# GNN layer: edge tiles narrowed from 128 to 125 edges, with chunk, buffer and view sizes re-derived

A Trainium2 kernel in raw Bass, reviewed for correctness before it was run.

## The reference

~~~python
import numpy as np
import jax
import jax.numpy as jnp
def _softmax(x, axis=-1):
    return jax.nn.softmax(x, axis=axis)
def _gelu(x):
    return jax.nn.gelu(x, approximate=True)
def _silu(x):
    return jax.nn.silu(x)
def _sigmoid(x):
    return jax.nn.sigmoid(x)
def _layernorm(x, axis=-1, eps=1e-05):
    m = jnp.mean(x, axis=axis, keepdims=True)
    v = jnp.var(x, axis=axis, keepdims=True)
    return (x - m) / jnp.sqrt(v + eps)
def _scatter_add(tgt, idx, src, axis=0):
    return tgt.at[idx].add(src)
def _segment_sum(src, seg, n):
    return jax.ops.segment_sum(src, seg, n)
kernel_name = 'mk_gnn_preln_d1_gnn_r8_18fdc4'
def setup_inputs(seed: int=0):
    np.random.seed(seed)
    _w = jnp.asarray
    def _rec_inputs():
        import jax
        import jax.numpy as jnp
        _gk = jax.random.key(seed)
        x = -8.776e-05 + 1 * jax.random.normal(jax.random.fold_in(_gk, 1), (12500, 128), jnp.float32)
        src = jax.random.randint(jax.random.fold_in(_gk, 2), (400000,), 0, 12500, jnp.int32)
        dst = jnp.minimum((12500 * jax.random.uniform(jax.random.fold_in(_gk, 3), (400000,)) ** 2.0).astype(jnp.int32), 99999)
        _o = jnp.argsort(dst, stable=True)
        src = src[_o]
        dst = dst[_o]
        edge_attr_64 = 0.000167468 + 1.0002 * jax.random.normal(jax.random.fold_in(_gk, 11), (400000, 64), jnp.float32)
        return (x, src, dst, edge_attr_64)
    x, src, dst, edge_attr_64 = _rec_inputs()
    def _L0_gnn_setup():
        import jax, jax.numpy as jnp
        import numpy as np
        N_NODES = 5000
        N_EDGES = 80000
        ATOM_DIM = 128
        BOND_DIM = 64
        HIDDEN = 128
        key = jax.random.key(seed)
        ks = jax.random.split(key, 11)
        x = jax.random.normal(ks[0], (N_NODES, ATOM_DIM), dtype=jnp.float32)
        edge_index = jax.random.randint(ks[1], (2, N_EDGES), 0, N_NODES, dtype=jnp.int64)
        edge_attr = jax.random.normal(ks[2], (N_EDGES, BOND_DIM), dtype=jnp.float32)
        s1 = 1.0 / np.sqrt(ATOM_DIM + BOND_DIM)
        s2 = 1.0 / np.sqrt(HIDDEN)
        s3 = 1.0 / np.sqrt(ATOM_DIM + HIDDEN)
        msg_w1 = jax.random.uniform(ks[3], (ATOM_DIM + BOND_DIM, HIDDEN), minval=-s1, maxval=s1, dtype=jnp.float32)
        msg_b1 = jax.random.uniform(ks[4], (HIDDEN,), minval=-s1, maxval=s1, dtype=jnp.float32)
        msg_w2 = jax.random.uniform(ks[5], (HIDDEN, HIDDEN), minval=-s2, maxval=s2, dtype=jnp.float32)
        msg_b2 = jax.random.uniform(ks[6], (HIDDEN,), minval=-s2, maxval=s2, dtype=jnp.float32)
        upd_w1 = jax.random.uniform(ks[7], (ATOM_DIM + HIDDEN, HIDDEN), minval=-s3, maxval=s3, dtype=jnp.float32)
        upd_b1 = jax.random.uniform(ks[8], (HIDDEN,), minval=-s3, maxval=s3, dtype=jnp.float32)
        upd_w2 = jax.random.uniform(ks[9], (HIDDEN, HIDDEN), minval=-s2, maxval=s2, dtype=jnp.float32)
        upd_b2 = jax.random.uniform(ks[10], (HIDDEN,), minval=-s2, maxval=s2, dtype=jnp.float32)
        return {'x': x, 'edge_index': edge_index, 'edge_attr': edge_attr, 'msg_w1': msg_w1, 'msg_b1': msg_b1, 'msg_w2': msg_w2, 'msg_b2': msg_b2, 'upd_w1': upd_w1, 'upd_b1': upd_b1, 'upd_w2': upd_w2, 'upd_b2': upd_b2}
    _L0_gnn_all = _L0_gnn_setup()
    _L0_gnn_in = {k: v for k, v in _L0_gnn_all.items() if k in ('msg_w1', 'msg_b1', 'msg_w2', 'msg_b2', 'upd_w1', 'upd_b1', 'upd_w2', 'upd_b2')}
    del _L0_gnn_all
    return {'x': x, 'src': src, 'dst': dst, 'edge_attr_64': edge_attr_64, 'L0_gnn_msg_w1': _L0_gnn_in['msg_w1'], 'L0_gnn_msg_b1': _L0_gnn_in['msg_b1'], 'L0_gnn_msg_w2': _L0_gnn_in['msg_w2'], 'L0_gnn_msg_b2': _L0_gnn_in['msg_b2'], 'L0_gnn_upd_w1': _L0_gnn_in['upd_w1'], 'L0_gnn_upd_b1': _L0_gnn_in['upd_b1'], 'L0_gnn_upd_w2': _L0_gnn_in['upd_w2'], 'L0_gnn_upd_b2': _L0_gnn_in['upd_b2']}
def reference(x, src, dst, edge_attr_64, L0_gnn_msg_w1, L0_gnn_msg_b1, L0_gnn_msg_w2, L0_gnn_msg_b2, L0_gnn_upd_w1, L0_gnn_upd_b1, L0_gnn_upd_w2, L0_gnn_upd_b2):
    import jax
    import jax.numpy as jnp
    def _L0_gnn_ref(x, edge_index, edge_attr, msg_w1, msg_b1, msg_w2, msg_b2, upd_w1, upd_b1, upd_w2, upd_b2):
        import jax, jax.numpy as jnp
        import numpy as np
        N_NODES = 5000
        N_EDGES = 80000
        ATOM_DIM = 128
        BOND_DIM = 64
        HIDDEN = 128
        row, col = (edge_index[0], edge_index[1])
        m_in = jnp.concatenate([x[row], edge_attr], axis=1)
        h = jax.nn.relu(m_in @ msg_w1 + msg_b1)
        messages = h @ msg_w2 + msg_b2
        aggregated = jax.ops.segment_sum(messages, col, num_segments=x.shape[0])
        u_in = jnp.concatenate([x, aggregated], axis=1)
        u = jax.nn.relu(u_in @ upd_w1 + upd_b1)
        updated_x = u @ upd_w2 + upd_b2
        return updated_x
    edge_index = jnp.stack([src, dst])
    h = jnp.maximum(_layernorm(x, axis=-1), 0.0)
    x = x + _L0_gnn_ref(h, edge_index, edge_attr_64, L0_gnn_msg_w1, L0_gnn_msg_b1, L0_gnn_msg_w2, L0_gnn_msg_b2, L0_gnn_upd_w1, L0_gnn_upd_b1, L0_gnn_upd_w2, L0_gnn_upd_b2)
    return x
_drawn_inputs = setup_inputs
def setup_inputs(seed=0):
    import zlib
    import numpy as np
    out = dict(_drawn_inputs(seed))
    spreads = {}
    factors = {'L0_gnn_upd_b1': 5.842}
    for name, (base, spread) in spreads.items():
        noise = np.random.default_rng([zlib.crc32(name.encode()), seed]).standard_normal(out[name].shape)
        drawn = base * np.exp(spread * noise) if base else spread * noise
        out[name] = jnp.asarray(drawn.astype(out[name].dtype))
    for name, factor in factors.items():
        out[name] = (out[name] * factor).astype(out[name].dtype)
    return out
~~~

## The kernel before

This version passed the check below.

Parts that the change does not touch are left out, as marked.

~~~python
from contextlib import ExitStack
import concourse.bass as bass
from concourse import mybir
F32 = mybir.dt.float32
I32 = mybir.dt.int32
ALU = mybir.AluOpType
ACT = mybir.ActivationFunctionType
AX_X = mybir.AxisListType.X
P = 128
UNROLL = 5
TILES = 5
CHUNK = TILES * P
WINDOW = 128
WIDE = 256
EARLY = 15
ROWS = 4
EPS = 1e-5
BACK = [1, 2, 2, 2, 2, 2]
BACK_AFTER_SIX = [2, 2, 2, 2, 2, 2]
PAIR = 2 * UNROLL + 1
CREDIT = 6
def after(step, back=0):
    return step + (CREDIT + 1 - back)
def gnn_layer(nc, x, src, dst_rows, dst_cols, attr, w_src, w_attr, b_msg1, w_msg2_t, b_msg2, w_node, w_agg, b_upd1,
              w_upd2, b_upd2, out):
    N, D = x.shape
    CHUNKS, K_ATTR, _ = attr.shape
    BODIES = (CHUNKS - EARLY) // UNROLL
    NP = N // (ROWS * UNROLL * 5)
    J = N // NP
    GROUPS = J // ROWS
    GBODIES = GROUPS // UNROLL
    BLOCK = UNROLL * ROWS
    WINDOWS = -(-N // WIDE)
    PADDED = max(WINDOWS * WIDE, N - 1 + WINDOW)
    CP = dst_rows.shape[0]
    CUT = [(0, NP // 16 * 16), (NP // 16 * 16, NP)]
    assert D == P and CHUNKS % UNROLL == 0 and EARLY % UNROLL == 0 and 2 * EARLY + GROUPS < BODIES and CP * UNROLL == CHUNKS
    assert GROUPS % UNROLL == 0 and GBODIES > 3 and NP <= P and NP * J == N
    table = nc.dram_tensor("table", (N, D), F32, kind="Internal").ap()
    ranges = nc.dram_tensor("ranges", (2, CHUNKS), F32, kind="Internal").ap()
# ... lines 42 to 44 left out
    with ExitStack() as ctx:
        def sb(name, shape, dt=F32):
            return ctx.enter_context(nc.sbuf_tensor(name, shape, dt))
        def ps(name, shape):
            return ctx.enter_context(nc.psum_tensor(name, shape, F32))
        def sem(name):
            return ctx.enter_context(nc.semaphore(name))
# ... lines 52 to 56 left out
        w_upd2_sb = sb("w_upd2_sb", [D, D])
        b_msg1_bc = sb("b_msg1_bc", [P, D])
        b_upd2_bc = sb("b_upd2_bc", [P, D])
        b_msg2_col = sb("b_msg2_col", [D, 1])
        b_upd1_col = sb("b_upd1_col", [D, 1])
        b_msg2_rep = sb("b_msg2_rep", [D, P])
        w_both = w_msg2_t_sb
        bias_both = b_msg2_rep
        identity = sb("identity", [P, P])
        eps = sb("eps", [P, 1])
        x_all = sb("x_all", [NP, J, D])
        update = sb("update", [P, PADDED])
        dst_rel = sb("dst_rel", [P, CHUNKS, TILES])
        dst_sb = dst_rel[:, :, :].bitcast(I32)
        bounds = sb("bounds", [CP, 3, UNROLL])
        base_bc = sb("base_bc", [P, CHUNKS])
        span_max = sb("span_max", [1, 1])
        span_int = sb("span_int", [1, 1], I32)
        rel = sb("rel", [P, TILES])
        index = sb("index", [P, UNROLL, TILES], I32)
        rows = sb("rows", [P, UNROLL, TILES, D])
        attr_space = sb("attr_space", [2 * K_ATTR, UNROLL * CHUNK])
        attrs = attr_space[0:K_ATTR, :].rearrange("f (k e) -> f k e", k=UNROLL)
        attrs_early = attr_space[K_ATTR:2 * K_ATTR, 0:CHUNK]
        span_row = attr_space[K_ATTR:K_ATTR + 1, CHUNK:CHUNK + CHUNKS]
        base_row = attr_space[K_ATTR:K_ATTR + 1, CHUNK + CHUNKS:CHUNK + 2 * CHUNKS].bitcast(I32)
        hidden = sb("hidden", [P, UNROLL, TILES * D])
        space = sb("space", [P, UNROLL * ROWS * D])
        mask = space[:, 0:2 * TILES * WINDOW].rearrange("p (k t w) -> p k t w", k=2, t=TILES)
        mask_wide = space[:, 0:TILES * WIDE].rearrange("p (t w) -> p t w", t=TILES)
        h_early_t = space[:, 2 * CHUNK:3 * CHUNK]
        h_early = space[:, 3 * CHUNK:4 * CHUNK].rearrange("p (t d) -> p t d", t=TILES)
        dst_chunks = attr_space[0:CP, :].bitcast(I32).rearrange("p (k f) -> p k f", k=UNROLL)
        part_space = sb("part_space", [P, 3 * WINDOW])
        part = part_space[:, 0:2 * WINDOW].rearrange("p (k w) -> p k w", k=2)
        mask_sum = part_space[:, 2 * WINDOW:3 * WINDOW]
        part_wide = part_space[:, 0:WIDE]
        index_early = sb("index_early", [P, EARLY, TILES], I32)
        early = sb("early", [P, EARLY, TILES, D])
        stats_early = sb("stats_early", [P, TILES, 6])
        sum_early = sb("sum_early", [P, TILES])
        gap_early = sb("gap_early", [P, TILES])
        squares_early = sb("squares_early", [P, TILES])
        rstd_early = sb("rstd_early", [P, TILES])
        shift_early = sb("shift_early", [P, TILES])
        stats = part_space[0:NP, 0:BLOCK * 6].rearrange("p (b q) -> p b q", q=6)
        mean_sum = sb("mean_sum", [NP, BLOCK])
        mean_gap = sb("mean_gap", [NP, BLOCK])
        squares = sb("squares", [NP, BLOCK])
        rstd = sb("rstd", [NP, J])
        shift = sb("shift", [NP, J])
        table_out = space[0:NP, :].rearrange("p (k r d) -> p k r d", k=UNROLL, r=ROWS)
        iota_sb = space[:, 0:WIDE]
        h = rows[0:NP, :, 0:ROWS, :]
        h_t = hidden[:, :, 0:ROWS * NP]
        u = h_t
        pre = ps("pre", [P, 2, 1024])
# ... lines 114 to 187 left out
        W_LOADS = [(w_src_sb[:, :], w_src), (w_node_sb[:, :], w_node), (b_msg1_bc[:, :], b_msg1.to_broadcast([P, D])),
                   (b_upd1_col[:, :], b_upd1)]
        W_LATE = [(w_msg2_t_sb[:, :], w_msg2_t), (b_msg2_col[:, :], b_msg2), (w_agg_sb[:, :], w_agg),
# ... lines 191 to 194 left out
        def _(sp):
            sp.dma_start(index_early[:, :, :], src[0:EARLY].rearrange("c p t -> p c t")).then_inc(index_early_loaded, 16)
            for k in range(UNROLL):
                j = k * ROWS
                sp.dma_start(x_all[0:CUT[0][1], j:j + ROWS, :], x_rows[0:CUT[0][1], j:j + ROWS, :]).then_inc(x_loaded[k], 16)
            sp.wait_ge(w_loaded, 16 * len(W_LOADS))
            for b, loaded in enumerate(x_block_loaded, 1):
# ... lines 202 to 211 left out
            def store_table(i):
                for k in range(UNROLL):
                    g = i * UNROLL + k
                    sp.wait_ge(table_made, after(g))
                    for p, q in CUT:
                        sp.dma_start(table_rows[p:q, bass.ds(g * ROWS, ROWS), :], table_out[p:q, k])\
                            .then_inc(table_stored[k], 16)
            store_table(0)
            for p, q in CUT:
                sp.dma_start(dst_chunks[p:q], dst_rows[p:q]).then_inc(dst_loaded, 16)
            store_table(1)
            sp.dma_start(dst_sb, dst_cols).then_inc(cols_loaded, 16)
            with sp.Fori(2, GBODIES) as i:
                store_table(i)
            sp.wait_ge(bounds_made, 2 * UNROLL + 1)
            sp.dma_start(ranges[0].rearrange("(p k) -> p k", k=UNROLL), bounds[:, 0, :]).then_inc(ranges_stored, 16)
            sp.dma_start(ranges[1].rearrange("(p k) -> p k", k=UNROLL), bounds[:, 2, :]).then_inc(ranges_stored, 16)
            sp.wait_ge(ranges_stored, 32)
            sp.dma_start(base_bc[:, :], ranges[0:1, :].to_broadcast([P, CHUNKS])).then_inc(base_loaded, 16)
            sp.dma_start(span_row, ranges[1:2, :]).then_inc(base_loaded, 16)
            def load_chunks(i, n, back, first=False):
                for k in range(UNROLL):
                    c = i * UNROLL + (k + EARLY)
                    sp.wait_ge(summed, after(n + k, back))
                    if not first:
                        load_index(i, k)
                    sp.dma_start(attrs[:, k, :], attr[bass.ds(c, 1)].rearrange("a f e -> f (a e)"))\
                        .then_inc(attr_loaded[k], 16)
            def load_pair(i, first=False):
                load_chunks(i * 2, i * PAIR, UNROLL, first)
                sp.wait_ge(summed, after(i * PAIR, UNROLL + 1))
                sp.dma_start(attrs_early, attr[bass.ds(i, 1)].rearrange("a f e -> f (a e)")).then_inc(attr_early_loaded, 16)
                load_chunks(i * 2 + 1, i * PAIR + (UNROLL + 1), UNROLL + 1)
            load_pair(0, first=True)
# ... lines 246 to 249 left out
            def store(g, groups):
                sp.wait_ge(o_made, after(g + groups - 1))
                for p, q in CUT:
                    sp.dma_start(out_rows[p:q, bass.ds(g * ROWS, groups * ROWS), :],
                                 x_all[p:q, bass.ds(g * ROWS, groups * ROWS), :]).then_inc(out_stored, 16)
            with sp.Fori(0, GBODIES - 1) as i:
                store(i * UNROLL, UNROLL)
            LAST = [4, 1]
            for n, groups in enumerate(LAST):
                store(GROUPS - UNROLL + sum(LAST[:n]), groups)
            sp.wait_ge(out_stored, 16 * len(CUT) * (GBODIES - 1 + len(LAST)))
        @block.gpsimd
        def _(pool):
            pool.memset(identity[:, :], 1.0).then_inc(pool_turns, 1)
            pool.wait_ge(pool_turns, 1)
            pool.affine_select(out=identity[:, :], in_=identity[:, :], compare_op=ALU.is_equal, fill=0.0, base=0,
                               pattern=[[-1, P]], channel_multiplier=1).then_inc(consts_made, 1)
            pool.memset(eps[:, :], EPS).then_inc(consts_made, 1)
            pool.iota(iota_sb, pattern=[[1, WIDE]], base=0, channel_multiplier=0,
                      allow_small_or_imprecise_dtypes=True).then_inc(iota_made, 1)
            pool.wait_ge(index_early_loaded, 16)
            for c in range(EARLY):
                for t in range(TILES):
                    pool.indirect_dma_start(early[:, c, t, :], None, x, bass.IndirectOffsetOnAxis(index_early[:, c, t:t + 1], 0))\
                        .then_inc(gathered_early, 16)
            for k in range(UNROLL):
                pool.wait_ge(table_stored[k], 16 * len(CUT) * GBODIES)
            with pool.Fori(0, BODIES) as i:
                for k in range(UNROLL):
                    pool.wait_ge(index_loaded[k], i * 16 + 16)
                    pool.sem_inc(pool_turns, 1)
                    for t in range(TILES):
                        pool.indirect_dma_start(rows[:, k, t, :], None, table,
                                                bass.IndirectOffsetOnAxis(index[:, k, t:t + 1], 0))\
                            .then_inc(gathered[k], 16)
        @block.tensor
        def _(pe):
            pe.wait_ge(w_loaded, 16 * len(W_LOADS))
            pe.wait_ge(consts_made, 2)
            def turn_h(g, k):
                pe.wait_ge(h_made, after(g))
                pe.wait_ge(h_t_made, after(g, BACK[k]))
                for r in range(ROWS):
                    last = pe.transpose(pre[:, k % 2, r * NP:(r + 1) * NP], h[:, k, r, :], identity[0:NP, 0:NP])
                last.then_inc(h_turned, 1)
            def node_products(g, k):
                pe.wait_ge(h_t_made, after(g))
                pe.wait_ge(table_made, after(g, BACK[k]))
                for r in range(ROWS):
                    last = pe.matmul(seg[0:NP, k % 2, r * D:(r + 1) * D], h_t[:, k, r * NP:(r + 1) * NP],
                                     w_src_sb[:, :], start=True, stop=True)
                last.then_inc(table_ready, 1)
                pe.wait_ge(update_made, after(g, BACK[k]))
                pe.matmul(pre[:, k % 2, 512:512 + ROWS * NP], w_node_sb[:, :], h_t[:, k, :],
                          start=True, stop=True).then_inc(update_ready, 1)
            def node_groups(i, last):
                for k in range(UNROLL):
                    if not last or k + 1 < UNROLL:
# ... lines 308 to 310 left out
            with pe.Fori(0, GBODIES - 1) as i:
                node_groups(i, False)
            node_groups(GBODIES - 1, True)
            pe.wait_ge(w_late_loaded, 16 * len(W_LATE))
            pe.wait_ge(b_rep_made, 1)
            pe.matmul(spare[:, 0:D], w_msg2_t_sb[:, :], w_agg_sb[:, :], start=True, stop=True)
            pe.matmul(spare[:, D:2 * D], b_msg2_rep[:, :], w_agg_sb[:, :], start=True, stop=True).then_inc(prod_ready, 1)
            def attr_products(i, n, k, back):
                pe.wait_ge(attr_loaded[k], i * 16 + 16)
                pe.wait_ge(summed, after(n + k, back[k]))
                for t in range(TILES):
                    last = pe.matmul(pre[:, k % 2, t * D:(t + 1) * D], attrs[:, k, t * P:(t + 1) * P],
                                     w_attr_sb[0:K_ATTR, :], start=True, stop=True)
                last.then_inc(pre_ready, 1)
            def early_products(i, n):
                pe.wait_ge(attr_early_loaded, i * 16 + 16)
                pe.wait_ge(early_moved, i + 1)
                pe.wait_ge(summed, after(n + UNROLL, 2))
                for t in range(TILES):
                    pe.matmul(pre[:, UNROLL % 2, t * D:(t + 1) * D], attrs_early[:, t * P:(t + 1) * P],
                              w_attr_sb[K_ATTR:, :], start=True, stop=False)
                    last = pe.matmul(pre[:, UNROLL % 2, t * D:(t + 1) * D], h_early_t[:, t * P:(t + 1) * P],
                                     w_src_sb[:, :], start=False, stop=True)
                last.then_inc(pre_ready, 1)
            def turn_early(i, n):
                pe.wait_ge(early_normal, i + 1)
                pe.wait_ge(summed, after(n + 3))
                for t in range(TILES):
                    last = pe.transpose(pre[:, 1, t * P:(t + 1) * P], h_early[:, t, :], identity[:, :])
                last.then_inc(early_turned, 1)
            def hidden_slot(k):
                return k if k < UNROLL else 2
            def hidden_sums(n, k):
                pe.wait_ge(masks_made, n + (k + 1))
                pe.wait_ge(relued, n + (k + 1))
                pe.wait_ge(part_copied, after(n + k, 1))
                for t in range(TILES):
                    last = pe.matmul(seg[:, 0, 0:WINDOW], hidden[:, hidden_slot(k), t * D:(t + 1) * D],
                                     mask[:, k % 2, t, :], start=(t == 0), stop=(t == TILES - 1))
                last.then_inc(hidden_summed, 1)
            def update_sums(n, k):
                pe.wait_ge(part_copied, after(n + k))
                pe.wait_ge(mask_sums_made, after(n + k))
                pe.wait_ge(accumulated, after(n + k, 1))
                pe.matmul(seg[:, 1, 0:WINDOW], w_both[:, :], part[:, k % 2, :], start=True, stop=False)
                pe.matmul(seg[:, 1, 0:WINDOW], bias_both[:, :], mask_sum, start=False, stop=True).then_inc(seg_ready, 1)
            def wide_sums(n, k):
                with pe.Fori(0, WINDOWS) as w:
                    pe.wait_ge(relued, n + (k + 1))
                    pe.wait_ge(wide_masks, (n + k) * WINDOWS + w + 1)
                    for t in range(TILES):
                        last = pe.matmul(seg[:, 0, 0:WIDE], hidden[:, hidden_slot(k), t * D:(t + 1) * D],
                                         mask_wide[:, t, :], start=(t == 0), stop=(t == TILES - 1))
                    last.then_inc(wide_summed, 1)
                    for t in range(TILES):
                        pe.matmul(seg[:, 1, 0:WIDE], bias_both[:, :], mask_wide[:, t, :], start=(t == 0), stop=False)
                    pe.wait_ge(wide_copied, (n + k) * WINDOWS + w + 1)
                    pe.matmul(seg[:, 1, 0:WIDE], w_both[:, :], part_wide, start=False, stop=True)\
                        .then_inc(wide_ready, 1)
            def edge_steps(i, n, wide, back=BACK, early=None):
                steps = UNROLL if early is None else UNROLL + 1
                for k in range(steps):
                    if k < UNROLL:
                        attr_products(i, n, k, back)
                    else:
                        early_products(early, n)
                    if early is not None and k == 4:
                        turn_early(early, n)
                    if wide:
# ... lines 380 to 403 left out
            with pe.Fori(0, GBODIES) as i:
                for k in range(UNROLL):
# ... lines 406 to 408 left out
                    for r in range(ROWS):
                        last = pe.matmul(bank[k][0:NP, r * D:(r + 1) * D], u[:, k, r * NP:(r + 1) * NP], w_upd2_sb[:, :],
                                         start=True, stop=True)
                    last.then_inc(o_ready, 1)
        @block.scalar
        def _(act):
            for k in range(UNROLL):
                j = k * ROWS
                act.dma_start(x_all[CUT[1][0]:NP, j:j + ROWS, :], x_rows[CUT[1][0]:NP, j:j + ROWS, :]).then_inc(x_loaded[k], 16)
            for tile, source in W_LOADS:
                act.dma_start(tile, source).then_inc(w_loaded, 16)
            for credited in (h_made, u_relued, update_made, update_ready, h_turned, hidden_summed, seg_ready, o_ready):
                act.sem_inc(credited, CREDIT)
            act.wait_ge(consts_made, 2)
            act.activation(rstd_early[:, 0:1], eps[:, :], ACT.Sqrt)
            def deviation(i):
                act.wait_ge(stats_made, i + 1)
                act.sem_inc(act_turns, 1)
                j = i * BLOCK
                act.activation(rstd[:, bass.ds(j, BLOCK)], squares[:, :], ACT.Sqrt,
                               scale=1.0 / D, bias=eps[0:NP, :]).then_inc(deviation_made, 1)
            def normalise(g, k):
                act.wait_ge(h_turned, after(g, UNROLL))
                act.sem_inc(act_turns, 1)
                for r in range(ROWS):
                    j = g * ROWS + r
                    last = act.activation(h[:, k, r, :], x_all[:, bass.ds(j, 1), :].rearrange("p a d -> p (a d)"),
                                          ACT.Relu, scale=rstd[:, bass.ds(j, 1)], bias=shift[:, bass.ds(j, 1)])
                last.then_inc(h_made, 1)
            def update_out(g, k):
                act.wait_ge(update_ready, after(g))
                act.sem_inc(act_turns, 1)
                act.activation(update[:, 0:N].rearrange("f (p j) -> f j p", j=J)[:, bass.ds(g * ROWS, ROWS), :],
                               pre[:, k % 2, 512:512 + ROWS * NP].rearrange("f (r p) -> f r p", r=ROWS), ACT.Identity,
                               bias=b_upd1_col[:, :]).then_inc(update_made, 1)
            def node_groups(i, last):
                for k in range(UNROLL):
                    if not last or k + 2 < UNROLL:
# ... lines 447 to 458 left out
            with act.Fori(0, GBODIES - 1) as i:
                node_groups(i, False)
            node_groups(GBODIES - 1, True)
            def relu_hidden(n, k):
                slot = k if k < UNROLL else 2
                act.wait_ge(summed, after(n + k))
                act.activation(hidden[:, slot, :], hidden[:, slot, :], ACT.Relu).then_inc(relued, 1)
            def early_h(i, k):
                if k == 2:
                    act.wait_ge(early_squares, i + 1)
                    act.activation(rstd_early[:, :], squares_early[:, :], ACT.Sqrt, scale=1.0 / D, bias=eps[:, :])\
                        .then_inc(early_deviation, 1)
                if k == 3:
                    act.wait_ge(early_scales, i + 1)
                    act.sem_inc(act_turns, 1)
                    for t in range(TILES):
                        last = act.activation(h_early[:, t, :], early[:, bass.ds(i, 1), t, :].rearrange("p a d -> p (a d)"),
                                              ACT.Relu, scale=rstd_early[:, t:t + 1], bias=shift_early[:, t:t + 1])
                    last.then_inc(early_normal, 1)
            with act.Fori(0, EARLY) as i:
                for k in range(UNROLL + 1):
                    relu_hidden(i * PAIR, k)
# ... lines 481 to 488 left out
            with act.Fori(0, GBODIES) as i:
                for k in range(UNROLL):
# ... lines 491 to 493 left out
                    act.activation(u[:, k].rearrange("f (r p) -> f r p", r=ROWS),
                                   update[:, 0:N].rearrange("f (p j) -> f j p", j=J)[:, bass.ds(g * ROWS, ROWS), :],
                                   ACT.Relu).then_inc(u_relued, 1)
        @block.vector
        def _(dve):
            for credited in (summed, mask_sums_made, part_copied, accumulated, h_t_made, table_made, o_made):
                dve.sem_inc(credited, CREDIT)
            dve.wait_ge(iota_made, 1)
            dve.tensor_copy(iota, iota_sb).then_inc(iota_moved, 1)
            dve.memset(update[:, N:PADDED], 0.0)
            def bound(piece):
# ... lines 505 to 507 left out
            def join_bounds():
                dve.wait_ge(bounds_made, 2 * UNROLL)
                dve.tensor_tensor(bounds[:, 2, :], bounds[:, 1, :], bounds[:, 0, :], ALU.subtract).then_inc(bounds_made, 1)
            def statistics(i, k):
                for r in range(ROWS):
                    j = (i * UNROLL + k) * ROWS + r
                    last = dve.bn_stats(stats[:, k * ROWS + r, :],
                                        x_all[:, bass.ds(j, 1), :].rearrange("p a d -> p (a d)"))
                last.then_inc(stats_taken, 1)
            def join_statistics(i):
                dve.wait_ge(stats_taken, i * UNROLL + UNROLL)
                _, mean_e, squares_e, _, mean_o, squares_o = (stats[:, :, q] for q in range(6))
                dve.tensor_tensor(mean_sum[:, :], mean_e, mean_o, ALU.add).then_inc(halves_joined, 1)
                dve.tensor_tensor(mean_gap[:, :], mean_e, mean_o, ALU.subtract).then_inc(halves_joined, 1)
                dve.tensor_tensor(squares[:, :], squares_e, squares_o, ALU.add).then_inc(halves_joined, 1)
                dve.wait_ge(halves_joined, i * 4 + 3)
                dve.tensor_tensor(mean_gap[:, :], mean_gap[:, :], mean_gap[:, :], ALU.mult).then_inc(halves_joined, 1)
# ... lines 525 to 534 left out
            def h_t_out(g, k):
                dve.wait_ge(h_turned, after(g))
                dve.wait_ge(update_ready, after(g, UNROLL))
                dve.tensor_copy(h_t[:, k, :], pre[:, k % 2, 0:ROWS * NP]).then_inc(h_t_made, 1)
            def table_rows_out(i, k, first):
                if not first:
                    dve.wait_ge(table_stored[k], i * (16 * len(CUT)))
                dve.wait_ge(table_ready, i * UNROLL + (k + 1))
                dve.tensor_tensor(table_out[:, k], seg[0:NP, k % 2, :].rearrange("p (r d) -> p r d", r=ROWS),
                                  b_msg1_bc[0:NP, :].unsqueeze(1).to_broadcast([NP, ROWS, D]), ALU.add)\
                    .then_inc(table_made, 1)
            def node_groups(i, more, first=False, pieces=()):
                between = {0: (1, 3), 1: (1, 4), 2: (2, 0), 3: (2, 1), 4: (2, 2)}
                for k in range(UNROLL):
# ... lines 549 to 551 left out
                    if more >= ahead:
                        if first and k == 2:
                            dve.wait_ge(x_block_loaded[1], 16 * len(CUT))
                        statistics(i + ahead, group)
                        if k == 1:
# ... lines 557 to 562 left out
            for k in range(UNROLL):
                dve.wait_ge(x_loaded[k], 16 * len(CUT))
                statistics(0, k)
            join_statistics(0)
            scales(0)
            h_t_out(0, 0)
            dve.wait_ge(x_block_loaded[0], 16 * len(CUT))
            for k in range(3):
                statistics(1, k)
            dve.wait_ge(w_loaded, 16 * len(W_LOADS))
            node_groups(0, 2, first=True)
            dve.wait_ge(x_block_loaded[2], 16 * len(CUT))
            with dve.Fori(1, GBODIES - 2) as i:
                node_groups(i, 2)
            dve.wait_ge(dst_loaded, 16 * len(CUT))
            node_groups(GBODIES - 2, 1, pieces=[[], [], [0], [1], [2]])
            node_groups(GBODIES - 1, 0, pieces=[[3, 4], [5, 6], [7, 8], [9], []])
            join_bounds()
            dve.wait_ge(w_late_loaded, 16 * len(W_LATE))
            dve.tensor_copy(b_msg2_rep[:, :], b_msg2_col[:, 0:1].to_broadcast([D, P])).then_inc(b_rep_made, 1)
            dve.wait_ge(base_loaded, 32)
            dve.tensor_copy(base_row, base_bc[K_ATTR:K_ATTR + 1, :]).then_inc(dve_step, 1)
            dve.tensor_reduce(span_max[:, :], span_row, AX_X, ALU.max).then_inc(dve_step, 1)
            dve.wait_ge(dve_step, 2)
            dve.tensor_copy(span_int[:, :], span_max[:, :]).then_inc(span_known, 1)
            dve.wait_ge(cols_loaded, 16)
            dve.tensor_tensor(dst_rel[:, :, :], dst_sb,
                              base_bc[:, :].unsqueeze(2).to_broadcast([P, CHUNKS, TILES]), ALU.subtract)\
                .then_inc(dve_step, 1)
            def sum_rows(i, n, k):
                dve.wait_ge(pre_ready, n + (k + 1))
                if k < UNROLL:
                    dve.wait_ge(gathered[k], i * (16 * TILES) + 16 * TILES)
                    dve.tensor_tensor(hidden[:, k, :], pre[:, k % 2, 0:TILES * D],
                                      rows[:, k].rearrange("p t d -> p (t d)"), ALU.add).then_inc(summed, 1)
                else:
                    dve.tensor_tensor(hidden[:, 2, :].rearrange("p (t d) -> p t d", t=TILES),
                                      pre[:, k % 2, 0:TILES * D].rearrange("p (t d) -> p t d", t=TILES),
                                      b_msg1_bc[:, :].unsqueeze(1).to_broadcast([P, TILES, D]), ALU.add)\
                        .then_inc(summed, 1)
            def early_rows(i, k):
                if k == 0:
                    for t in range(TILES):
                        last = dve.bn_stats(stats_early[:, t, :], early[:, bass.ds(i, 1), t, :].rearrange("p a d -> p (a d)"))
                    last.then_inc(early_stats, 1)
                if k == 1:
                    dve.wait_ge(early_stats, i + 1)
                    _, mean_e, squares_e, _, mean_o, squares_o = (stats_early[:, :, q] for q in range(6))
                    dve.tensor_tensor(sum_early[:, :], mean_e, mean_o, ALU.add).then_inc(early_joined, 1)
                    dve.tensor_tensor(gap_early[:, :], mean_e, mean_o, ALU.subtract).then_inc(early_joined, 1)
                    dve.tensor_tensor(squares_early[:, :], squares_e, squares_o, ALU.add).then_inc(early_joined, 1)
                    dve.wait_ge(early_joined, i * 4 + 3)
                    dve.tensor_tensor(gap_early[:, :], gap_early[:, :], gap_early[:, :], ALU.mult).then_inc(early_joined, 1)
                    dve.wait_ge(early_joined, i * 4 + 4)
                    dve.scalar_tensor_tensor(squares_early[:, :], gap_early[:, :], D / 4.0, squares_early[:, :],
                                             ALU.mult, ALU.add).then_inc(early_squares, 1)
                if k == 2:
                    dve.wait_ge(early_deviation, i + 1)
                    dve.reciprocal(rstd_early[:, :], rstd_early[:, :]).then_inc(early_rstd, 1)
                    dve.wait_ge(early_rstd, i + 1)
                    dve.scalar_tensor_tensor(shift_early[:, :], sum_early[:, :], -0.5, rstd_early[:, :],
                                             ALU.mult, ALU.mult).then_inc(early_scales, 1)
                if k == 4:
                    dve.wait_ge(early_turned, i + 1)
                    dve.tensor_copy(h_early_t, pre[:, 1, 0:TILES * P]).then_inc(early_moved, 1)
            def make_masks(c, n, k, back):
                dve.wait_ge(hidden_summed, after(n + k, back[k]))
                dve.wait_ge(mask_sums_made, after(n + k, back[k]))
                dve.tensor_tensor(mask[:, k % 2], iota[:, 0:WINDOW].unsqueeze(1).to_broadcast([P, TILES, WINDOW]),
                                  dst_rel[:, bass.ds(c, 1), :].rearrange("p a t -> p (a t)").unsqueeze(2)
                                  .to_broadcast([P, TILES, WINDOW]), ALU.is_equal).then_inc(masks_made, 1)
            def sum_masks(n, k):
                dve.wait_ge(masks_made, n + (k + 1))
                dve.wait_ge(seg_ready, after(n + k, 1))
                dve.tensor_reduce(mask_sum, mask[:, k % 2].rearrange("p t w -> p w t"), AX_X, ALU.add)\
                    .then_inc(mask_sums_made, 1)
            def copy_sums(n, k, back):
                dve.wait_ge(hidden_summed, after(n + k))
                dve.wait_ge(seg_ready, after(n + k, back[k]))
                dve.tensor_copy(part[:, k % 2, :], seg[:, 0, 0:WINDOW]).then_inc(part_copied, 1)
            def accumulate(c, n, k):
                base = dve.value_load(base_row[0:1, bass.ds(c, 1)], min_val=0, max_val=N - 1)
                dve.wait_ge(seg_ready, after(n + k))
                dve.wait_ge(accumulated, after(n + k, 1))
                columns = update[:, bass.ds(base, WINDOW)]
                dve.tensor_tensor(columns, seg[:, 1, 0:WINDOW], columns, ALU.add).then_inc(accumulated, 1)
            def accumulate_wide(c, n, k):
                dve.tensor_scalar(rel[:, :], dst_rel[:, bass.ds(c, 1), :].rearrange("p a t -> p (a t)"),
                                  base_bc[:, bass.ds(c, 1)], None, ALU.add).then_inc(rel_made, 1)
                with dve.Fori(0, WINDOWS) as w:
                    m = (n + k) * WINDOWS + w
                    dve.wait_ge(rel_made, m + n + (k + 1))
                    dve.tensor_tensor(mask_wide, iota.unsqueeze(1).to_broadcast([P, TILES, WIDE]),
                                      rel[:, :].unsqueeze(2).to_broadcast([P, TILES, WIDE]), ALU.is_equal)\
                        .then_inc(wide_masks, 1)
                    dve.wait_ge(wide_masks, m + 1)
                    dve.tensor_scalar(rel[:, :], rel[:, :], -float(WIDE), None, ALU.add).then_inc(rel_made, 1)
                    dve.wait_ge(wide_summed, m + 1)
                    dve.tensor_copy(part_wide, seg[:, 0, 0:WIDE]).then_inc(wide_copied, 1)
                    dve.wait_ge(wide_ready, m + 1)
                    columns = update[:, bass.ds(w * WIDE, WIDE)]
                    dve.tensor_tensor(columns, seg[:, 1, 0:WIDE], columns, ALU.add).then_inc(wide_added, 1)
                    dve.wait_ge(wide_added, m + 1)
            def edge_steps(i, n, wide, back=BACK, early=None):
                steps = UNROLL if early is None else UNROLL + 1
                def chunk(k):
# ... lines 669 to 702 left out
            dve.tensor_copy(w_both[:, :], spare[:, 0:D]).then_inc(both_made, 1)
            dve.tensor_copy(bias_both[:, :], spare[:, D:2 * D]).then_inc(both_made, 1)
            dve.wait_ge(update_made, after(GROUPS - 1))
            dve.wait_ge(span_known, 1)
            dve.wait_ge(iota_moved, 1)
            dve.wait_ge(dve_step, 3)
            for k in range(UNROLL):
                dve.wait_ge(table_stored[k], 16 * len(CUT) * GBODIES)
            dve.wait_ge(gathered_early, 16 * EARLY * TILES)
            span = dve.value_load(span_int[0:1, 0:1], min_val=0, max_val=N)
            with dve.If(span < WINDOW):
# ... lines 714 to 725 left out
def kernel(x, src, dst, edge_attr_64, L0_gnn_msg_w1, L0_gnn_msg_b1, L0_gnn_msg_w2, L0_gnn_msg_b2, L0_gnn_upd_w1,
# ... lines 727 to 729 left out
    from concourse.bass_utils import run_bass_kernel_spmd
    x, src, dst, attr = (np.asarray(a) for a in (x, src, dst, edge_attr_64))
    w1, b1, w2, b2 = (np.asarray(a) for a in (L0_gnn_msg_w1, L0_gnn_msg_b1, L0_gnn_msg_w2, L0_gnn_msg_b2))
    u1, ub1, u2, ub2 = (np.asarray(a) for a in (L0_gnn_upd_w1, L0_gnn_upd_b1, L0_gnn_upd_w2, L0_gnn_upd_b2))
    n, d = x.shape
    e, k_attr = attr.shape
    chunks = e // CHUNK
    arrays = {
        "x": x,
        "src": src.reshape(chunks, TILES, P).transpose(0, 2, 1),
        "dst_rows": dst.reshape(chunks // UNROLL, UNROLL, CHUNK),
        "dst_cols": dst.reshape(chunks, TILES, P).transpose(2, 0, 1),
        "attr": attr.reshape(chunks, CHUNK, k_attr).transpose(0, 2, 1),
        "w_src": w1[:d], "w_attr": w1[d:], "b_msg1": b1.reshape(1, d), "w_msg2_t": w2.T, "b_msg2": b2.reshape(d, 1),
        "w_node": u1[:d], "w_agg": u1[d:], "b_upd1": ub1.reshape(d, 1), "w_upd2": u2, "b_upd2": ub2.reshape(1, d),
    }
    nc = bacc.Bacc("TRN2", target_bir_lowering=False, num_devices=1)
    arrays = {"in_" + name: np.ascontiguousarray(a) for name, a in arrays.items()}
    args = {name[3:]: nc.dram_tensor(name, a.shape, mybir.dt.from_np(a.dtype), kind="ExternalInput").ap()
            for name, a in arrays.items()}
    out = nc.dram_tensor("out", (n, d), F32, kind="ExternalOutput").ap()
# ... lines 751 to 753 left out
~~~

## The change

The change cuts the 400000 edges into tiles of 125 instead of 128, so that a chunk is 625 edges and there are 640 chunks. The per-chunk bounds then fill all 128 partitions (`CP` = 128). Edge-side tensors, gathers, matmul operands and masks shrink to `EDGES` partitions, while feature-side tiles keep 128. The early path still normalises gathered rows of `x`, transposes them and multiplies them by `w_src`, now with 125-column blocks packed into `h_early_t`.

~~~diff
--- before.py
+++ after.py
@@ -6,11 +6,12 @@
 ALU = mybir.AluOpType
 ACT = mybir.ActivationFunctionType
 AX_X = mybir.AxisListType.X
 P = 128
+EDGES = 125
 UNROLL = 5
 TILES = 5
-CHUNK = TILES * P
+CHUNK = TILES * EDGES
 WINDOW = 128
 WIDE = 256
 EARLY = 15
 ROWS = 4
@@ -65,41 +66,41 @@
         identity = sb("identity", [P, P])
         eps = sb("eps", [P, 1])
         x_all = sb("x_all", [NP, J, D])
         update = sb("update", [P, PADDED])
-        dst_rel = sb("dst_rel", [P, CHUNKS, TILES])
+        dst_rel = sb("dst_rel", [EDGES, CHUNKS, TILES])
         dst_sb = dst_rel[:, :, :].bitcast(I32)
         bounds = sb("bounds", [CP, 3, UNROLL])
         base_bc = sb("base_bc", [P, CHUNKS])
         span_max = sb("span_max", [1, 1])
         span_int = sb("span_int", [1, 1], I32)
-        rel = sb("rel", [P, TILES])
-        index = sb("index", [P, UNROLL, TILES], I32)
+        rel = sb("rel", [EDGES, TILES])
+        index = sb("index", [EDGES, UNROLL, TILES], I32)
         rows = sb("rows", [P, UNROLL, TILES, D])
         attr_space = sb("attr_space", [2 * K_ATTR, UNROLL * CHUNK])
         attrs = attr_space[0:K_ATTR, :].rearrange("f (k e) -> f k e", k=UNROLL)
         attrs_early = attr_space[K_ATTR:2 * K_ATTR, 0:CHUNK]
         span_row = attr_space[K_ATTR:K_ATTR + 1, CHUNK:CHUNK + CHUNKS]
         base_row = attr_space[K_ATTR:K_ATTR + 1, CHUNK + CHUNKS:CHUNK + 2 * CHUNKS].bitcast(I32)
         hidden = sb("hidden", [P, UNROLL, TILES * D])
         space = sb("space", [P, UNROLL * ROWS * D])
-        mask = space[:, 0:2 * TILES * WINDOW].rearrange("p (k t w) -> p k t w", k=2, t=TILES)
-        mask_wide = space[:, 0:TILES * WIDE].rearrange("p (t w) -> p t w", t=TILES)
+        mask = space[0:EDGES, 0:2 * TILES * WINDOW].rearrange("p (k t w) -> p k t w", k=2, t=TILES)
+        mask_wide = space[0:EDGES, 0:TILES * WIDE].rearrange("p (t w) -> p t w", t=TILES)
         h_early_t = space[:, 2 * CHUNK:3 * CHUNK]
-        h_early = space[:, 3 * CHUNK:4 * CHUNK].rearrange("p (t d) -> p t d", t=TILES)
+        h_early = space[0:EDGES, 3 * CHUNK:3 * CHUNK + TILES * D].rearrange("p (t d) -> p t d", t=TILES)
         dst_chunks = attr_space[0:CP, :].bitcast(I32).rearrange("p (k f) -> p k f", k=UNROLL)
         part_space = sb("part_space", [P, 3 * WINDOW])
         part = part_space[:, 0:2 * WINDOW].rearrange("p (k w) -> p k w", k=2)
-        mask_sum = part_space[:, 2 * WINDOW:3 * WINDOW]
+        mask_sum = part_space[0:EDGES, 2 * WINDOW:3 * WINDOW]
         part_wide = part_space[:, 0:WIDE]
-        index_early = sb("index_early", [P, EARLY, TILES], I32)
-        early = sb("early", [P, EARLY, TILES, D])
-        stats_early = sb("stats_early", [P, TILES, 6])
-        sum_early = sb("sum_early", [P, TILES])
-        gap_early = sb("gap_early", [P, TILES])
-        squares_early = sb("squares_early", [P, TILES])
-        rstd_early = sb("rstd_early", [P, TILES])
-        shift_early = sb("shift_early", [P, TILES])
+        index_early = sb("index_early", [EDGES, EARLY, TILES], I32)
+        early = sb("early", [EDGES, EARLY, TILES, D])
+        stats_early = sb("stats_early", [EDGES, TILES, 6])
+        sum_early = sb("sum_early", [EDGES, TILES])
+        gap_early = sb("gap_early", [EDGES, TILES])
+        squares_early = sb("squares_early", [EDGES, TILES])
+        rstd_early = sb("rstd_early", [EDGES, TILES])
+        shift_early = sb("shift_early", [EDGES, TILES])
         stats = part_space[0:NP, 0:BLOCK * 6].rearrange("p (b q) -> p b q", q=6)
         mean_sum = sb("mean_sum", [NP, BLOCK])
         mean_gap = sb("mean_gap", [NP, BLOCK])
         squares = sb("squares", [NP, BLOCK])
@@ -216,9 +217,9 @@
                     for p, q in CUT:
                         sp.dma_start(table_rows[p:q, bass.ds(g * ROWS, ROWS), :], table_out[p:q, k])\
                             .then_inc(table_stored[k], 16)
             store_table(0)
-            for p, q in CUT:
+            for p, q in ((0, CP // 2), (CP // 2, CP)):
                 sp.dma_start(dst_chunks[p:q], dst_rows[p:q]).then_inc(dst_loaded, 16)
             store_table(1)
             sp.dma_start(dst_sb, dst_cols).then_inc(cols_loaded, 16)
             with sp.Fori(2, GBODIES) as i:
@@ -278,9 +279,9 @@
                 for k in range(UNROLL):
                     pool.wait_ge(index_loaded[k], i * 16 + 16)
                     pool.sem_inc(pool_turns, 1)
                     for t in range(TILES):
-                        pool.indirect_dma_start(rows[:, k, t, :], None, table,
+                        pool.indirect_dma_start(rows[0:EDGES, k, t, :], None, table,
                                                 bass.IndirectOffsetOnAxis(index[:, k, t:t + 1], 0))\
                             .then_inc(gathered[k], 16)
         @block.tensor
         def _(pe):
@@ -318,53 +319,53 @@
             def attr_products(i, n, k, back):
                 pe.wait_ge(attr_loaded[k], i * 16 + 16)
                 pe.wait_ge(summed, after(n + k, back[k]))
                 for t in range(TILES):
-                    last = pe.matmul(pre[:, k % 2, t * D:(t + 1) * D], attrs[:, k, t * P:(t + 1) * P],
+                    last = pe.matmul(pre[0:EDGES, k % 2, t * D:(t + 1) * D], attrs[:, k, t * EDGES:(t + 1) * EDGES],
                                      w_attr_sb[0:K_ATTR, :], start=True, stop=True)
                 last.then_inc(pre_ready, 1)
             def early_products(i, n):
                 pe.wait_ge(attr_early_loaded, i * 16 + 16)
                 pe.wait_ge(early_moved, i + 1)
                 pe.wait_ge(summed, after(n + UNROLL, 2))
                 for t in range(TILES):
-                    pe.matmul(pre[:, UNROLL % 2, t * D:(t + 1) * D], attrs_early[:, t * P:(t + 1) * P],
+                    pe.matmul(pre[0:EDGES, UNROLL % 2, t * D:(t + 1) * D], attrs_early[:, t * EDGES:(t + 1) * EDGES],
                               w_attr_sb[K_ATTR:, :], start=True, stop=False)
-                    last = pe.matmul(pre[:, UNROLL % 2, t * D:(t + 1) * D], h_early_t[:, t * P:(t + 1) * P],
+                    last = pe.matmul(pre[0:EDGES, UNROLL % 2, t * D:(t + 1) * D], h_early_t[:, t * EDGES:(t + 1) * EDGES],
                                      w_src_sb[:, :], start=False, stop=True)
                 last.then_inc(pre_ready, 1)
             def turn_early(i, n):
                 pe.wait_ge(early_normal, i + 1)
                 pe.wait_ge(summed, after(n + 3))
                 for t in range(TILES):
-                    last = pe.transpose(pre[:, 1, t * P:(t + 1) * P], h_early[:, t, :], identity[:, :])
+                    last = pe.transpose(pre[:, 1, t * P:t * P + EDGES], h_early[:, t, :], identity[0:EDGES, 0:EDGES])
                 last.then_inc(early_turned, 1)
             def hidden_slot(k):
                 return k if k < UNROLL else 2
             def hidden_sums(n, k):
                 pe.wait_ge(masks_made, n + (k + 1))
                 pe.wait_ge(relued, n + (k + 1))
                 pe.wait_ge(part_copied, after(n + k, 1))
                 for t in range(TILES):
-                    last = pe.matmul(seg[:, 0, 0:WINDOW], hidden[:, hidden_slot(k), t * D:(t + 1) * D],
+                    last = pe.matmul(seg[:, 0, 0:WINDOW], hidden[0:EDGES, hidden_slot(k), t * D:(t + 1) * D],
                                      mask[:, k % 2, t, :], start=(t == 0), stop=(t == TILES - 1))
                 last.then_inc(hidden_summed, 1)
             def update_sums(n, k):
                 pe.wait_ge(part_copied, after(n + k))
                 pe.wait_ge(mask_sums_made, after(n + k))
                 pe.wait_ge(accumulated, after(n + k, 1))
                 pe.matmul(seg[:, 1, 0:WINDOW], w_both[:, :], part[:, k % 2, :], start=True, stop=False)
-                pe.matmul(seg[:, 1, 0:WINDOW], bias_both[:, :], mask_sum, start=False, stop=True).then_inc(seg_ready, 1)
+                pe.matmul(seg[:, 1, 0:WINDOW], bias_both[0:EDGES, :], mask_sum, start=False, stop=True).then_inc(seg_ready, 1)
             def wide_sums(n, k):
                 with pe.Fori(0, WINDOWS) as w:
                     pe.wait_ge(relued, n + (k + 1))
                     pe.wait_ge(wide_masks, (n + k) * WINDOWS + w + 1)
                     for t in range(TILES):
-                        last = pe.matmul(seg[:, 0, 0:WIDE], hidden[:, hidden_slot(k), t * D:(t + 1) * D],
+                        last = pe.matmul(seg[:, 0, 0:WIDE], hidden[0:EDGES, hidden_slot(k), t * D:(t + 1) * D],
                                          mask_wide[:, t, :], start=(t == 0), stop=(t == TILES - 1))
                     last.then_inc(wide_summed, 1)
                     for t in range(TILES):
-                        pe.matmul(seg[:, 1, 0:WIDE], bias_both[:, :], mask_wide[:, t, :], start=(t == 0), stop=False)
+                        pe.matmul(seg[:, 1, 0:WIDE], bias_both[0:EDGES, :], mask_wide[:, t, :], start=(t == 0), stop=False)
                     pe.wait_ge(wide_copied, (n + k) * WINDOWS + w + 1)
                     pe.matmul(seg[:, 1, 0:WIDE], w_both[:, :], part_wide, start=False, stop=True)\
                         .then_inc(wide_ready, 1)
             def edge_steps(i, n, wide, back=BACK, early=None):
@@ -419,9 +420,9 @@
                 act.dma_start(tile, source).then_inc(w_loaded, 16)
             for credited in (h_made, u_relued, update_made, update_ready, h_turned, hidden_summed, seg_ready, o_ready):
                 act.sem_inc(credited, CREDIT)
             act.wait_ge(consts_made, 2)
-            act.activation(rstd_early[:, 0:1], eps[:, :], ACT.Sqrt)
+            act.activation(rstd_early[:, 0:1], eps[0:EDGES, :], ACT.Sqrt)
             def deviation(i):
                 act.wait_ge(stats_made, i + 1)
                 act.sem_inc(act_turns, 1)
                 j = i * BLOCK
@@ -461,13 +462,13 @@
             node_groups(GBODIES - 1, True)
             def relu_hidden(n, k):
                 slot = k if k < UNROLL else 2
                 act.wait_ge(summed, after(n + k))
-                act.activation(hidden[:, slot, :], hidden[:, slot, :], ACT.Relu).then_inc(relued, 1)
+                act.activation(hidden[0:EDGES, slot, :], hidden[0:EDGES, slot, :], ACT.Relu).then_inc(relued, 1)
             def early_h(i, k):
                 if k == 2:
                     act.wait_ge(early_squares, i + 1)
-                    act.activation(rstd_early[:, :], squares_early[:, :], ACT.Sqrt, scale=1.0 / D, bias=eps[:, :])\
+                    act.activation(rstd_early[:, :], squares_early[:, :], ACT.Sqrt, scale=1.0 / D, bias=eps[0:EDGES, :])\
                         .then_inc(early_deviation, 1)
                 if k == 3:
                     act.wait_ge(early_scales, i + 1)
                     act.sem_inc(act_turns, 1)
@@ -586,20 +587,20 @@
             dve.wait_ge(dve_step, 2)
             dve.tensor_copy(span_int[:, :], span_max[:, :]).then_inc(span_known, 1)
             dve.wait_ge(cols_loaded, 16)
             dve.tensor_tensor(dst_rel[:, :, :], dst_sb,
-                              base_bc[:, :].unsqueeze(2).to_broadcast([P, CHUNKS, TILES]), ALU.subtract)\
+                              base_bc[0:EDGES, :].unsqueeze(2).to_broadcast([EDGES, CHUNKS, TILES]), ALU.subtract)\
                 .then_inc(dve_step, 1)
             def sum_rows(i, n, k):
                 dve.wait_ge(pre_ready, n + (k + 1))
                 if k < UNROLL:
                     dve.wait_ge(gathered[k], i * (16 * TILES) + 16 * TILES)
-                    dve.tensor_tensor(hidden[:, k, :], pre[:, k % 2, 0:TILES * D],
-                                      rows[:, k].rearrange("p t d -> p (t d)"), ALU.add).then_inc(summed, 1)
+                    dve.tensor_tensor(hidden[0:EDGES, k, :], pre[0:EDGES, k % 2, 0:TILES * D],
+                                      rows[0:EDGES, k].rearrange("p t d -> p (t d)"), ALU.add).then_inc(summed, 1)
                 else:
-                    dve.tensor_tensor(hidden[:, 2, :].rearrange("p (t d) -> p t d", t=TILES),
-                                      pre[:, k % 2, 0:TILES * D].rearrange("p (t d) -> p t d", t=TILES),
-                                      b_msg1_bc[:, :].unsqueeze(1).to_broadcast([P, TILES, D]), ALU.add)\
+                    dve.tensor_tensor(hidden[0:EDGES, 2, :].rearrange("p (t d) -> p t d", t=TILES),
+                                      pre[0:EDGES, k % 2, 0:TILES * D].rearrange("p (t d) -> p t d", t=TILES),
+                                      b_msg1_bc[0:EDGES, :].unsqueeze(1).to_broadcast([EDGES, TILES, D]), ALU.add)\
                         .then_inc(summed, 1)
             def early_rows(i, k):
                 if k == 0:
                     for t in range(TILES):
@@ -623,15 +624,16 @@
                     dve.scalar_tensor_tensor(shift_early[:, :], sum_early[:, :], -0.5, rstd_early[:, :],
                                              ALU.mult, ALU.mult).then_inc(early_scales, 1)
                 if k == 4:
                     dve.wait_ge(early_turned, i + 1)
-                    dve.tensor_copy(h_early_t, pre[:, 1, 0:TILES * P]).then_inc(early_moved, 1)
+                    dve.tensor_copy(h_early_t.rearrange("p (t e) -> p t e", t=TILES),
+                                    pre[:, 1, 0:TILES * P].rearrange("p (t e) -> p t e", t=TILES)[:, :, 0:EDGES]).then_inc(early_moved, 1)
             def make_masks(c, n, k, back):
                 dve.wait_ge(hidden_summed, after(n + k, back[k]))
                 dve.wait_ge(mask_sums_made, after(n + k, back[k]))
-                dve.tensor_tensor(mask[:, k % 2], iota[:, 0:WINDOW].unsqueeze(1).to_broadcast([P, TILES, WINDOW]),
+                dve.tensor_tensor(mask[:, k % 2], iota[0:EDGES, 0:WINDOW].unsqueeze(1).to_broadcast([EDGES, TILES, WINDOW]),
                                   dst_rel[:, bass.ds(c, 1), :].rearrange("p a t -> p (a t)").unsqueeze(2)
-                                  .to_broadcast([P, TILES, WINDOW]), ALU.is_equal).then_inc(masks_made, 1)
+                                  .to_broadcast([EDGES, TILES, WINDOW]), ALU.is_equal).then_inc(masks_made, 1)
             def sum_masks(n, k):
                 dve.wait_ge(masks_made, n + (k + 1))
                 dve.wait_ge(seg_ready, after(n + k, 1))
                 dve.tensor_reduce(mask_sum, mask[:, k % 2].rearrange("p t w -> p w t"), AX_X, ALU.add)\
@@ -647,14 +649,14 @@
                 columns = update[:, bass.ds(base, WINDOW)]
                 dve.tensor_tensor(columns, seg[:, 1, 0:WINDOW], columns, ALU.add).then_inc(accumulated, 1)
             def accumulate_wide(c, n, k):
                 dve.tensor_scalar(rel[:, :], dst_rel[:, bass.ds(c, 1), :].rearrange("p a t -> p (a t)"),
-                                  base_bc[:, bass.ds(c, 1)], None, ALU.add).then_inc(rel_made, 1)
+                                  base_bc[0:EDGES, bass.ds(c, 1)], None, ALU.add).then_inc(rel_made, 1)
                 with dve.Fori(0, WINDOWS) as w:
                     m = (n + k) * WINDOWS + w
                     dve.wait_ge(rel_made, m + n + (k + 1))
-                    dve.tensor_tensor(mask_wide, iota.unsqueeze(1).to_broadcast([P, TILES, WIDE]),
-                                      rel[:, :].unsqueeze(2).to_broadcast([P, TILES, WIDE]), ALU.is_equal)\
+                    dve.tensor_tensor(mask_wide, iota[0:EDGES, :].unsqueeze(1).to_broadcast([EDGES, TILES, WIDE]),
+                                      rel[:, :].unsqueeze(2).to_broadcast([EDGES, TILES, WIDE]), ALU.is_equal)\
                         .then_inc(wide_masks, 1)
                     dve.wait_ge(wide_masks, m + 1)
                     dve.tensor_scalar(rel[:, :], rel[:, :], -float(WIDE), None, ALU.add).then_inc(rel_made, 1)
                     dve.wait_ge(wide_summed, m + 1)
@@ -735,11 +737,11 @@
     e, k_attr = attr.shape
     chunks = e // CHUNK
     arrays = {
         "x": x,
-        "src": src.reshape(chunks, TILES, P).transpose(0, 2, 1),
+        "src": src.reshape(chunks, TILES, EDGES).transpose(0, 2, 1),
         "dst_rows": dst.reshape(chunks // UNROLL, UNROLL, CHUNK),
-        "dst_cols": dst.reshape(chunks, TILES, P).transpose(2, 0, 1),
+        "dst_cols": dst.reshape(chunks, TILES, EDGES).transpose(2, 0, 1),
         "attr": attr.reshape(chunks, CHUNK, k_attr).transpose(0, 2, 1),
         "w_src": w1[:d], "w_attr": w1[d:], "b_msg1": b1.reshape(1, d), "w_msg2_t": w2.T, "b_msg2": b2.reshape(d, 1),
         "w_node": u1[:d], "w_agg": u1[d:], "b_upd1": ub1.reshape(d, 1), "w_upd2": u2, "b_upd2": ub2.reshape(1, d),
     }
~~~

## The check

The check is the build for the chip, then a run in the instruction-level simulator with its race detector on. The run must end, and the outputs must be finite and agree with the reference within bounds. The ways it can end:

A. it passes
B. a data race: two accesses to the same memory (SBUF, PSUM or DRAM) that nothing orders, a PSUM bank conflict among them
C. a semaphore race: a wait that different increments can meet, or an increment or clear that is not ordered with a wait and can change what the wait sees
D. deadlock or hang: instructions wait on each other for ever, whether the build finds the cycle, the simulator stops, or the run times out
E. NaN or inf turns up in an output or on the way
F. wrong values: finite, but they differ from the reference by more than the check allows
G. a read of memory that was never written or still holds another tile's data, or an access out of bounds
H. the build refuses the kernel: no space, an operand or instruction that the hardware rules do not allow, or a check of the builder such as low-precision accumulation
I. the chip stops the program with an error

## The review, before the run

**Sizes.** N = 12500 gives NP = 125, J = 100, GROUPS = 25, GBODIES = 5. CHUNK = 625, CHUNKS = 640, BODIES = 125, CP = 128. The asserts hold: 640 % 5 = 0, 30 + 25 < 125, 128·5 = 640.

**Views of `space` (2560 columns).** This is the riskiest area, because `CHUNK`, `TILES * WINDOW` and `TILES * D` used to be the same number, 640.
- `mask = space[0:EDGES, 0:2 * TILES * WINDOW]` covers columns 0..1279.
- `h_early_t = space[:, 2 * CHUNK:3 * CHUNK]` now covers 1250..1874. Before, it began at 1280.
- `h_early` covers 1875..2514 and fits.

So columns 1250..1279 belong to two live buffers. They are `mask[:, 1, 4, 98:128]` and the first 30 columns of tile 0 in `h_early_t`.

Accesses to the shared bytes in a six-step body:
- DVE writes `mask[:, 1]` in `make_masks` at k = 1, 3, 5.
- PE reads it in `hidden_sums`, and DVE reads it in `sum_masks`.
- DVE writes `h_early_t` in `early_rows` at k = 4.
- PE reads `h_early_t` in `early_products` at step 5.

The copy into `h_early_t` waits only for `early_turned`. PE issues `turn_early` at step 4, before that step's mask work. `pre` is double-buffered, so `hidden_sums(n, 3)` most likely follows `turn_early`. Nothing in `early_rows` waits for `hidden_summed` or `mask_sums_made` of step 3, so DVE can overwrite mask 3 while PE still has to read it.

In the other direction, `make_masks` at k = 5 waits for `hidden_summed` with back 2, that is step 3, and for `mask_sums_made` of step 3. Neither covers the PE read in `early_products`. A preceding `sum_rows(5)`, through `pre_ready`, would.

The old layout needed none of these orderings. They could exist by accident in the left-out body of DVE's `edge_steps`: `early_rows` after a wait on `seg_ready` of step 3, and `sum_rows` before `make_masks`. The same-engine pair `sum_masks(3)` and the copy also needs ordering; the code elsewhere waits on DVE's own semaphores for such hazards, as with `wide_masks` before `rel` is rewritten.

**Does this path run?** Yes. All 15 pairs use it. Edge density is at least about 16 per node, so a chunk of 625 spans about 40 nodes, below WINDOW. The narrow branch is taken, and the wide one stays idle.

**Checked and found safe**
- `attr_space` is [128, 3125]. `dst_chunks` uses all 128 rows, `attrs_early` columns 0..624, `span_row` 625..1264, `base_row` 1265..1904. SP waits for `bounds_made` before it reuses them.
- `dst_loaded`: two DMAs give 32, and the wait is 16·len(CUT) = 32.
- `gathered[k]`: 5 DMAs of 16 per body against `i * 80 + 80`.
- Host layouts: `src`, `dst_cols` and `attr` all place edge t·125 + p alike. `ranges` flattens p·5 + k to the chunk number.
- Transposes: 125×128 in, 125×125 identity, 128×125 out. The copy skips the three unwritten columns of each block, so there is no unwritten read.
- Contractions use 125 rows on both operands. `bias_both[0:EDGES]` is right because its rows are identical.
- PSUM: blocks at t·128 never cross a bank. M = 125 touches the same quadrants as 128.
- SBUF: the resized tensors add about 60 bytes per partition. The total is about 212.2 KB, against about 208 KiB (212992 bytes) usable according to the Trainium skill's SBUF page. It is tight but fits.
- `update`: base ≤ 12499 plus 128 is within 12627.

**Least trust:** the unchanged `h_early_t` offset of `2 * CHUNK` beside a mask of 1280 columns. Unordered accesses would be reported before the values are compared. If the hidden order covers them, the kernel passes.

A 0.20, B 0.67, C 0.01, D 0.02, E 0.01, F 0.05, G 0.02, H 0.02, I 0.00

Forecast: B

## The result

The version failed with a data race.

~~~text
RaceCondition: Single-core race (core 0)
WRITE(space) without proper synchronization with prior op READ(space) which is PE instruction #281, but this WRITE is only synchronized with PE instructions through #276.
Prior Instruction I-1158 :  PE Matmult out=[dt.float32@seg_set:[[1024, 128], [1, 128]]] in=[dt.float32@space_set+1152:[[2560, 125], [1, 128]], dt.float32@hidden_set+2432:[[3200, 125], [1, 128]]] start_tensor_calc=False stop_tensor_calc=True tile_size=(128, 128) tile_position=(0, 0)  update:S[hidden_summed]++1
Current Instruction I-3607 : DVE TensorCopy wait:S[early_turned]>=R[DVE_tmp_3470] out=[dt.float32@space_set+1250:[[2560, 128], [1, 625]]] in=[dt.float32@pre_set+1024:[[2048, 128], [128, 5], [1, 125]]]  update:S[early_moved]++1
~~~

## The repair

A later version passed the same check. Against the failing version:

~~~diff
--- before.py
+++ after.py
@@ -79,20 +79,20 @@
         attr_space = sb("attr_space", [2 * K_ATTR, UNROLL * CHUNK])
         attrs = attr_space[0:K_ATTR, :].rearrange("f (k e) -> f k e", k=UNROLL)
         attrs_early = attr_space[K_ATTR:2 * K_ATTR, 0:CHUNK]
         span_row = attr_space[K_ATTR:K_ATTR + 1, CHUNK:CHUNK + CHUNKS]
         base_row = attr_space[K_ATTR:K_ATTR + 1, CHUNK + CHUNKS:CHUNK + 2 * CHUNKS].bitcast(I32)
         hidden = sb("hidden", [P, UNROLL, TILES * D])
         space = sb("space", [P, UNROLL * ROWS * D])
         mask = space[0:EDGES, 0:2 * TILES * WINDOW].rearrange("p (k t w) -> p k t w", k=2, t=TILES)
         mask_wide = space[0:EDGES, 0:TILES * WIDE].rearrange("p (t w) -> p t w", t=TILES)
-        h_early_t = space[:, 2 * CHUNK:3 * CHUNK]
-        h_early = space[0:EDGES, 3 * CHUNK:3 * CHUNK + TILES * D].rearrange("p (t d) -> p t d", t=TILES)
+        h_early_t = space[:, 2 * TILES * WINDOW:2 * TILES * WINDOW + CHUNK]
+        h_early = space[0:EDGES, 3 * TILES * D:4 * TILES * D].rearrange("p (t d) -> p t d", t=TILES)
         dst_chunks = attr_space[0:CP, :].bitcast(I32).rearrange("p (k f) -> p k f", k=UNROLL)
         part_space = sb("part_space", [P, 3 * WINDOW])
         part = part_space[:, 0:2 * WINDOW].rearrange("p (k w) -> p k w", k=2)
         mask_sum = part_space[0:EDGES, 2 * WINDOW:3 * WINDOW]
         part_wide = part_space[:, 0:WIDE]
         index_early = sb("index_early", [EDGES, EARLY, TILES], I32)
         early = sb("early", [EDGES, EARLY, TILES, D])
         stats_early = sb("stats_early", [EDGES, TILES, 6])
         sum_early = sb("sum_early", [EDGES, TILES])
~~~

## Why

**The fault.** `CHUNK` fell from 640 to 625, but the mask's columns did not shrink with it. In `space`, `mask = space[0:EDGES, 0:2 * TILES * WINDOW]` still takes columns 0..1279. `h_early_t = space[:, 2 * CHUNK:3 * CHUNK]` was left as written, so it moved from 1280..1919 to 1250..1874. In the version before, `CHUNK`, `TILES * WINDOW` and `TILES * D` were all 640 and the two views met without overlap. Afterwards they share columns 1250..1279.

**The message, decoded.**
- The current instruction writes `space_set+1250:[[2560, 128], [1, 625]]` and updates `early_moved`. This is the `dve.tensor_copy` into `h_early_t` in `early_rows` at `k == 4`.
- The prior instruction reads `space_set+1152:[[2560, 125], [1, 128]]`. Since 1152 = 640 + 4·128, this is `mask[:, 1, 4, :]`, columns 1152..1279.
- Its other operand starts at `hidden_set+2432`, and 2432 = 3·640 + 4·128, so it is slot 3, tile 4. It updates `hidden_summed`. It is therefore the last matmul of `hidden_sums(n, 3)`.
- The common bytes are 30 columns on 125 partitions.

**The order.** On PE, `turn_early` is issued at step 4 and increments `early_turned`. The mask matmuls of step 3 come after it. On DVE, the copy waits for `early_turned` and for nothing that those matmuls signal.

The tool's numbers fit: DVE is ordered after PE #276, and the read is #281. If only the matmuls and transposes are numbered here, #276 is the last transpose and #277 to #281 are the five matmuls. That numbering is an inference, because the lines between are left out.

Both accesses belong to the same trip of the early loop. Waiting for one trip's `early_turned` covers all PE work of earlier trips. Which trip it was, the message does not say.

**The repair.** `h_early_t` now starts at `2 * TILES * WINDOW` = 1280 and ends at 1904, so it shares nothing with the mask. That line removes the fault itself: the two buffers are apart again and no new ordering is needed.

The second line moves `h_early` from 1875..2514 to 1920..2559. The old place did not take part in the reported race. Left there, it would have shared columns 1875..1904 with `h_early_t`, which now ends at 1904; whether that overlap alone would have raced was not run. Both lines form one cure; nothing is hidden from the checker, and no line in the repair is unrelated. The repaired version passed the same check.

**Not settled.** The reverse hazard is not shown. `make_masks` at step 5 writes `mask[:, 1]`, and so the first 30 columns of `h_early_t`, columns that `early_products` reads. Whether DVE reaches that write before or after `sum_rows` of step 5 depends on lines left out. The order of `sum_masks(n, 3)` against the copy on DVE is equally out of sight. The repair removes the overlap for all of these. What values the failing version would have produced is not run.

## On a chip

Possibly: the copy could replace 30 columns of the step-3 mask with normalised features before PE reads them, which would give finite wrong sums with no error raised. This rests on the code and on the Trainium skill's overview page, "The Big Picture", which says engines run in parallel unless a semaphore orders them and calls unsynchronised access to the same memory a real hazard. No chip run is shown, and how often the timing would go wrong is unknown.

## The review in hindsight

The forecast was right, and the deciding step was to work out the views of `space` in columns: "So columns 1250..1279 belong to two live buffers." The review then named the very pair the tool reported, the copy into `h_early_t` against `hidden_sums(n, 3)`. It gave the reason that the copy "waits only for `early_turned`", which PE increments before the mask matmuls of step 3.

The part it could only call likely, that `hidden_sums(n, 3)` follows `turn_early` on PE, stands in left-out lines; the message bears it out. Its reservation that a hidden wait on DVE might order the two by accident was fair, and the tool's "only synchronized with PE instructions through #276" closes it.

Its second hazard, `make_masks` at step 5 against `early_products`, is neither confirmed nor refuted by the run. Its view that the tensors fit in SBUF is borne out by the repaired version, which builds with the same tensor sizes.

## What to carry to other kernels

When a change separates constants that used to be equal, recompute the first and last column of every view carved from a shared buffer, including the lines the change leaves alone. Here `2 * CHUNK` stood for the end of a mask whose size is `2 * TILES * WINDOW`, and the two differed by 30 columns. Write an offset in terms of the buffer it has to clear. When one view moves, check its next neighbour too, since the first line of the repair alone would have overlapped `h_early`.
